# A change to a kernel

A Trainium2 kernel in raw Bass. Each change is traced through the code before it is run; then its result is given, and at the end why.

## The inputs

The reference program's inputs, by name, type and shape:

~~~text
x: float32 [1250, 512]
src: int32 [21250]
dst: int32 [21250]
edge_attr_64: float32 [21250, 64]
edge_type_32: int32 [21250]
edge_weight1: float32 [21250, 1]
L0_gnn_bases: float32 [8, 512, 512]
L0_gnn_w_comp: float32 [32, 8]
L0_gnn_h_bias: float32 [512]
L1_gnn_W1: float32 [1088, 512]
L1_gnn_b1: float32 [512]
L1_gnn_W2: float32 [512, 512]
L1_gnn_b2: float32 [512]
L1_gnn_W3: float32 [1024, 512]
L1_gnn_b3: float32 [512]
L1_gnn_W4: float32 [512, 512]
L1_gnn_b4: float32 [512]
L1_gnn_gamma: float32 [512]
L1_gnn_beta: float32 [512]
~~~

## The kernel

This version passes the check below. Parts that the changes do not touch are left out, as marked.

~~~python
from contextlib import ExitStack
import concourse.bass as bass
from concourse import mybir
F32 = mybir.dt.float32
F32R = mybir.dt.float32r
I32 = mybir.dt.int32
ALU = mybir.AluOpType
ACT = mybir.ActivationFunctionType
AX_X = mybir.AxisListType.X
P = 128
N = 1250
E = 21250
D = 512
KC = D // P
ED = 64
R = 32
NB = 8
NP = 125
NT = N // NP
NP_CUTS = (slice(0, 112), slice(112, NP))
TG = 4
GROUPS = -(-E // (P * TG * 2)) * 2
T = GROUPS * TG
# ... lines 24 to 26 left out
WN = 16
WINDOWS = -(-N // WN)
NPAD = N + WN
BR = ED
ROWS = 8
BANKS = 8
QT = P // R
TQ = T // QT
# ... lines 35 to 46 stand in the diff
def carrier(eng, turns):
    return lambda: eng.sem_inc(turns, 1)
def gnn_kernel(nc, x, src_t, dst_t, dst_e, etype, norm_t, edge_attr, bases, w_comp, h_bias, w1, b1,
               w2, b2, w3, b3, w4, b4, gamma, beta, out):
    h0_rows = nc.dram_tensor("h0_rows", [N, D], F32, kind="Internal").ap()
    xa_rows = nc.dram_tensor("xa_rows", [N, D], F32, kind="Internal").ap()
    xb_parts = nc.dram_tensor("xb_parts", [NPAD, 2, D], F32, kind="Internal").ap()
    by_tile = "(t p) f -> p t f"
    x_v = x.rearrange(by_tile, p=NP)
    out_v = out.rearrange(by_tile, p=NP)
    h0_v = h0_rows.rearrange(by_tile, p=NP)
    xa_v = xa_rows.rearrange(by_tile, p=NP)
    xb_v = xb_parts[0:N, :, :].rearrange("(t p) h f -> p t h f", p=NP)
    with ExitStack() as whole:
        def sbuf(stack, name, shape, dt=F32):
            return stack.enter_context(nc.sbuf_tensor(name, shape, dt))
        def psum(stack, name, shape):
            return stack.enter_context(nc.psum_tensor(name, shape, F32))
        def sem(stack, name):
            return stack.enter_context(nc.semaphore(name))
        src_idx = sbuf(whole, "src_idx", [P, T], I32)
        dst_idx = sbuf(whole, "dst_idx", [P, T], I32)
        dst_row = sbuf(whole, "dst_row", [P, T], I32)
        dst_rel = sbuf(whole, "dst_rel", [P, T + ROWS])
        wide = sbuf(whole, "wide", [1, 1], I32)
        win_node = sbuf(whole, "win_node", [P, T])
        iota = sbuf(whole, "iota", [P, WN])
        ident = sbuf(whole, "ident", [P, P])
        x1 = sbuf(whole, "x1", [NP, NT, D])
        layer0 = whole.enter_context(ExitStack())
        coef = sbuf(layer0, "coef", [P, T + ROWS, NB])
        with ExitStack() as st:
# ... lines 79 to 83 left out
            with ExitStack() as types:
# ... lines 85 to 88 left out
        with ExitStack() as st:
            G = sbuf(st, "G", [P, KC, NB, NPAD])
            with ExitStack() as st2:
                layer0_stages(nc, st2, sbuf, psum, sem, G, first_parts, x1, src_idx, dst_idx, dst_row,
                              dst_rel, win_node, coef, iota, ident, wide, src_t, dst_t, norm_t, etype,
                              w_comp, x_v, h0_v, h0_rows, bases, h_bias)
# ... lines 95 to 101 stand in the diff
                w2_lo = sbuf(edge_st, "w2_lo", [P, KC, D], F32R)
                wc_hi = sbuf(edge_st, "wc_hi", [P, D], F32R)
# ... lines 104 to 118 stand in the diff
    ROUNDS = 2
    TR = NT // ROUNDS
    W = TR * NP
    pieces = NB * KC
    with ExitStack() as scatter:
        rows = sbuf(scatter, "rows", [P, ROWS, D])
# ... lines 125 to 155 left out
    mv = temp(at, NT * 2, NP).rearrange("p (t k) -> p t k", k=2)
# ... lines 157 to 168 left out
    ps = psum(st, "l0_ps", [P, BANKS, 512])
# ... lines 170 to 195 left out
    rows_in = [sem(st, f"rows_in{i}") for i in range(ROWS)]
# ... lines 197 to 236 left out
    def products(eng, q, bank):
        for c in range(KC):
            mm = eng.matmul(ps[:, bank, c * NB * WN:(c + 1) * NB * WN],
# ... lines 240 to 251 left out
    with nc.Block() as block:
        @block.sync
        def _(eng):
# ... lines 255 to 277 left out
        def _(eng):
# ... lines 279 to 415 left out
        def _(eng):
# ... lines 417 to 433 left out
            def normalise(i):
                own = slice(2 * i, 2 * i + 2)
# ... lines 436 to 441 left out
            def coefs(k):
# ... lines 443 to 448 left out
                own = coef[:, g0 * QT:g1 * QT, :]
# ... lines 450 to 533 left out
            general = eng.value_load(wide[0:1, 0:1], min_val=0, max_val=1)
            with eng.If(general == 0):
                starts = [eng.alloc_register(f"l0_start{k}") for k in range(TG)]
                eng.sem_inc(added, BANKS)
                def turns(i0, i1, build=True):
                    with eng.Fori(i0, i1, 1) as i:
                        for half in range(2):
                            t0 = ROWS * i + half * TG
# ... lines 542 to 580 left out
            def low_parts(g):
                s = g % 2
                eng.wait_ge(hi_at, 2 * g + 1)
                eng.tensor_tensor(wb_lo[:, s, :], wb[:, s, :], wb_hi[:, s, :].bitcast(F32),
                                  ALU.subtract).then_inc(lo_at, 1)
                eng.wait_ge(hi_at, 2 * g + 2)
                eng.tensor_tensor(g_lo[:, s, :], g_part(*divmod(g, pieces)), g_hi[:, s, :].bitcast(F32),
                                  ALU.subtract).then_inc(lo_at, 1)
            for r in range(ROUNDS):
# ... lines 590 to 595 left out
                for k in range(TR):
                    own = x1[:, r * TR + k, :]
# ... lines 598 to 614 stand in the diff
    std = sbuf(st, "std1", [NP, NT])
# ... lines 616 to 618 left out
    rows_b = sbuf(st, "rows_b", [NP, 2, D])
    parts_b = sbuf(st, "parts_b", [NP, 2, 2, D], F32R)
    pad_b = sbuf(st, "pad_b", [WN, 2, D], F32R)
    tp = psum(st, "tp1", [P, 2, D])
    ps = psum(st, "ab_ps", [P, 4, D])
    w1_in = [sem(st, f"w1_in{a}") for a in range(2)]
    b1_in = sem(st, "b1_in")
    edge_in = sem(st, "edge_in")
    edge_hi = sem(st, "edge_hi")
# ... lines 628 to 631 left out
    h_at = sem(st, "h1_at")
# ... lines 633 to 639 stand in the diff
    ab_at = sem(st, "ab_at")
# ... lines 641 to 644 left out
    by_chunk = "p (c n) -> p c n"
    with nc.Block() as block:
        @block.sync
        def _(eng):
            for a in range(2):
                eng.dma_start(w1ab[:, a * KC:(a + 1) * KC, :],
                              w1[a * D:(a + 1) * D, :].rearrange("(c p) n -> p c n", p=P))\
                    .then_inc(w1_in[a], 16)
# ... lines 653 to 663 stand in the diff
                eng.wait_ge(ab_at, 2 * t + 1)
                for own in NP_CUTS:
                    eng.dma_start(xa_v[own, t, :], rows_a[own, t % 2, :]).then_inc(ab_out[t % 2], 16)
                eng.wait_ge(parts_at, 2 * t + 2)
                for own in NP_CUTS:
                    eng.dma_start(xb_v[own, t, :, :], parts_b[own, t % 2, :, :].bitcast(F32))\
# ... lines 670 to 674 left out
        def _(eng):
            def h_part(t):
                eng.tensor_scalar(h1[:, t, :], x1[:, t, :], mv[:, t, 0:1], rstd[:, t:t + 1],
                                  ALU.subtract, ALU.mult).then_inc(norm_at, 1)
                eng.wait_ge(norm_at, 2 + t)
# ... lines 680 to 689 stand in the diff
                if t >= 2:
                    eng.wait_ge(ab_out[t % 2], 64 * (t // 2))
                eng.tensor_copy(rows_a[:, t % 2, :], ps[0:NP, 2 * (t % 2), :]).then_inc(ab_at, 1)
                wait(eng, parts_at, 2 * (t - 1))
                eng.tensor_tensor(rows_b[:, t % 2, :], ps[0:NP, 2 * (t % 2) + 1, :], b1b[:, :],
                                  ALU.add).then_inc(ab_at, 1)
                eng.wait_ge(parts_at, 2 * t + 1)
                eng.tensor_tensor(parts_b[:, t % 2, 1, :], rows_b[:, t % 2, :],
                                  parts_b[:, t % 2, 0, :].bitcast(F32), ALU.subtract)\
                    .then_inc(parts_at, 1)
            eng.memset(eps[:, :], EPS).then_inc(eps_at, 1)
            for t in range(NT):
                eng.bn_stats(stats[:, t, :], x1[:, t, :]).then_inc(stat, 1)
            for t in range(NT):
                eng.wait_ge(stat, t + 1)
                eng.bn_aggr(mv[:, t, :], stats[:, t, :]).then_inc(stat, 1)
# ... lines 706 to 710 left out
            for n in range(CH):
                eng.wait_ge(w1_hi_at, n + 1)
                eng.tensor_tensor(w1_lo[:, n, :], w1ab[:, n, :], w1_hi[:, n, :].bitcast(F32),
                                  ALU.subtract).then_inc(w1_lo_at, 1)
# ... lines 715 to 722 left out
            for t in range(NT):
# ... lines 724 to 726 left out
                    ht_low(t + 1)
# ... lines 728 to 742 stand in the diff
                eng.wait_ge(ab_at, 2 * t + 2)
                if t >= 2:
                    eng.wait_ge(ab_out[t % 2], 64 * (t // 2))
                eng.activation(parts_b[:, t % 2, 0, :], rows_b[:, t % 2, :], ACT.Copy)\
                    .then_inc(parts_at, 1)
            for n in range(CH):
                if n % KC == 0:
                    eng.wait_ge(w1_in[n // KC], 16)
                eng.activation(w1_hi[:, n, :], w1ab[:, n, :], ACT.Copy).then_inc(w1_hi_at, 1)
                if n == KC - 1:
                    eng.wait_ge(stat, 2 * NT)
                    eng.wait_ge(eps_at, 1)
                    eng.activation(std[:, :], mv[:, :, 1:2].squeeze(2), ACT.Sqrt, bias=eps[:, :])\
                        .then_inc(std_at, 1)
# ... lines 757 to 778 stand in the diff
                mm.then_inc(tp_done, 1)
            transposes(0)
# ... lines 781 to 787 stand in the diff
                    for c in range(KC):
                        n = a * KC + c
                        if t == 0:
# ... lines 791 to 810 stand in the diff
    dst_b = sbuf(st, "dst_b", [P, 2, TG * P], I32)
    one = sbuf(st, "one", [P, 2, TG, WN])
    idx_b = sbuf(st, "idx_b", [P, 1], I32)
    pz1 = psum(st, "pz1", [P, 2, D])
    pt = psum(st, "pt", [P, 2, D])
    pz2 = psum(st, "pz2", [P, 2, D])
    pg = psum(st, "pg", [P, 2, D])
# ... lines 818 to 846 left out
    g_one = sem(st, "g_one")
# ... lines 848 to 856 stand in the diff
        return 2 * TG * i + TG * d + k
    def count(i, d, per=16):
        return per * i + per * (d // 2 + 1)
    def steps(eng, step, first, last):
        lo, hi = 3, GROUPS - 4
        hi -= (hi - lo + 1) % 2
        for j in range(first, lo):
            step(0, j, j)
        with eng.Fori(0, (hi - lo + 1) // 2, 1) as i:
            for p in range(2):
                step(i, lo + p, None)
        for j in range(hi + 1, last + 1):
            step(0, j, j)
    def there(j, d):
        return j is None or 0 <= j + d < GROUPS
    def pe_program(eng, general):
        carry = carrier(eng, pe_turns)
        def edge_products(i, d, k):
# ... lines 875 to 879 left out
            wait(eng, z1_at, tile(i, d, k) - 1)
# ... lines 881 to 883 left out
            rows = ED if general else BR + 2 * WN
            eng.matmul(pz1[:, k % 2, :], ea_n[0:rows, s, k * P:(k + 1) * P], wx[0:rows, k, :],
                       start=False, stop=True).then_inc(z1_mm, 1)
        def transposes(i, d, k):
# ... lines 888 to 890 left out
            for c in range(KC):
                mm = eng.transpose(pt[:, k % 2, c * P:(c + 1) * P],
                                   U1[:, d % 2, k * D + c * P:k * D + (c + 1) * P], ident[:, :])
            mm.then_inc(t_mm, 1)
        def hidden_products(i, d, k):
# ... lines 896 to 898 left out
            for c in range(KC):
                for part, w in ((h_hi, w2_hi), (h_hi, w2_lo), (h_lo, w2_hi)):
                    mm = eng.matmul(pz2[:, k % 2, :], part[:, k % 2, c * P:(c + 1) * P], w[:, c, :],
# ... lines 902 to 904 left out
        def window_products(s, k):
            for c in range(KC):
                mm = eng.matmul(pg[:, k % 2, c * WN:(c + 1) * WN], U2[:, s, k * D + c * P:k * D + (c + 1) * P],
# ... lines 908 to 922 left out
        def plain_step(i, d, j):
# ... lines 924 to 931 left out
        def step(i, d, j):
            if there(j, 0):
                hidden_products(i, d, 1)
            if there(j, -2):
                sum_products(i, d - 2, 0)
                sum_products(i, d - 2, 1)
            if there(j, 3):
                edge_products(i, d + 3, 0)
            if there(j, 0):
                hidden_products(i, d, 2)
            if there(j, -2):
                sum_products(i, d - 2, 2)
            if there(j, 1):
                transposes(i, d + 1, 0)
                transposes(i, d + 1, 1)
            if there(j, 3):
                edge_products(i, d + 3, 1)
            if there(j, 0):
                hidden_products(i, d, 3)
            if there(j, -2):
                sum_products(i, d - 2, 3)
            if there(j, 1):
                hidden_products(i, d + 1, 0)
            if there(j, 3):
                edge_products(i, d + 3, 2)
            if there(j, 1):
                transposes(i, d + 1, 2)
            if there(j, 3):
# ... lines 960 to 966 stand in the diff
            eng.wait_ge(z1_at, tile(i, d, TG))
            wait(eng, t_mm, tile(i, d - 1, 0))
            eng.activation(U1[:, d % 2, :], X[:, d % 2, :], ACT.Sigmoid, scale=-1.0).then_inc(sig1, 1)
        def sigmoid_2(i, d):
            eng.wait_ge(z2_at, tile(i, d, TG))
            wait(eng, sum_mm, tile(i, d - 1, 0))
# ... lines 973 to 980 left out
        def hi_part(i, d, k):
            t = tile(i, d, k)
            eng.wait_ge(t_mm, t + 1)
            wait(eng, z2_mm, t - 1)
            eng.activation(h_hi[:, k % 2, :], pt[:, k % 2, :], ACT.Identity).then_inc(hi_at, 1)
        def plain_step(i, d, j):
# ... lines 987 to 995 left out
        def step(i, d, j):
            if there(j, -2):
                arc(U2, i, d - 2, sig2, arc2)
            if there(j, 0):
                hi_part(i, d, 1)
            if there(j, -2):
                sine(U2, i, d - 2, arc2, sin2)
            if there(j, 1):
                arc(U1, i, d + 1, sig1, arc1)
            if there(j, 0):
                hi_part(i, d, 2)
            if there(j, 1):
                sine(U1, i, d + 1, arc1, sin1)
            if there(j, -1):
                sigmoid_2(i, d - 1)
            if there(j, 0):
                hi_part(i, d, 3)
            if there(j, 2):
                sigmoid_1(i, d + 2)
            if there(j, 1):
                hi_part(i, d + 1, 0)
        steps(eng, plain_step if general else step, -2, GROUPS + 1)
    def dve_program(eng, general):
# ... lines 1019 to 1031 left out
        def preactivation(i, d, k):
# ... lines 1033 to 1037 left out
            own = X[:, d % 2, k * D:(k + 1) * D]
# ... lines 1039 to 1065 left out
        def sum_up(i, d, k):
# ... lines 1067 to 1073 left out
            else:
                eng.wait_ge(g_at, t * WINDOWS + 1)
                eng.tensor_copy(node[:, :], dst_idx[:, bass.ds(t, 1)]).then_inc(g_node, 1)
                with eng.Fori(0, WINDOWS, 1) as w:
                    n = t * WINDOWS + w
                    eng.wait_ge(g_node, n + t + 1)
                    eng.tensor_scalar(one[:, s, k, :], iota[:, :], node[:, :], None,
                                      ALU.is_equal).then_inc(g_one, 1)
                    eng.wait_ge(g_one, n + 1)
                    eng.tensor_scalar(node[:, :], node[:, :], -float(WN), None, ALU.add)\
                        .then_inc(g_node, 1)
# ... lines 1085 to 1090 stand in the diff
                for k in range(TG):
                    preactivation(i, d, k)
                times(U1, X, i, d, sin1, hid)
# ... lines 1094 to 1099 left out
        def step(i, d, j):
            if there(j, -2):
                eng.reg_load(starts, dst_row[0:1, bass.ds(tile(i, d - 2, 0), TG)])
            if there(j, 0):
                lo_part(i, d, 1)
            if there(j, 2):
                preactivation(i, d + 2, 0)
                preactivation(i, d + 2, 1)
            if there(j, 3):
                window_rows(i, d + 3)
            if there(j, 2):
                preactivation(i, d + 2, 2)
            if there(j, -2):
                times(U2, X2, i, d - 2, sin2, msg)
            if there(j, 2):
                preactivation(i, d + 2, 3)
            if there(j, 0):
                lo_part(i, d, 2)
# ... lines 1118 to 1123 stand in the diff
                lo_part(i, d, 3)
                second_preactivation(i, d, 1)
            if there(j, -2):
                sum_up(i, d - 2, 1)
            if there(j, 0):
                second_preactivation(i, d, 2)
            if there(j, 1):
                lo_part(i, d + 1, 0)
            if there(j, -1):
                one_hots(i, d - 1)
            if there(j, 0):
                second_preactivation(i, d, 3)
            if there(j, -2):
# ... lines 1137 to 1143 stand in the diff
        def rows_of_edges(i, d):
            s = d % 2
            if d >= 2:
                eng.wait_ge(a_in[s], count(i, d - 2, 64))
            wait(eng, hid, grp(i, d) - 1)
            for k in range(TG):
                t = tile(i, d, k)
                eng.indirect_dma_start(X[:, s, k * D:(k + 1) * D], None, xa_rows,
                                       bass.IndirectOffsetOnAxis(ap=src_idx[:, t:t + 1], axis=0))\
                    .then_inc(a_in[s], 16)
            if general:
                add_rows_of_nodes(i, d)
        def add_rows_of_nodes(i, d):
            s = d % 2
            eng.wait_ge(a_in[s], count(i, d, 64))
            for k in range(TG):
                t = tile(i, d, k)
                eng.tensor_copy(idx_b[:, :], dst_row[:, bass.ds(t, 1)]).then_inc(ib_at, 1)
# ... lines 1162 to 1167 left out
                own = X[:, s, k * D:(k + 1) * D]
                for h in range(2):
                    eng.tensor_tensor(own, own, XB[:, h, :], ALU.add).then_inc(xb_at, 1)
                    eng.wait_ge(xb_at, 2 * t + h + 1)
            eng.sem_inc(x_at, 1)
        def left_sides(i, d):
            s = d % 2
            eng.wait_ge(ea_in[s], count(i, d, 48))
            wait(eng, z1_mm, tile(i, d - 1, 0))
# ... lines 1177 to 1179 left out
            eng.tensor_tensor(ea_hl[0:ED, s, :], ea[0:ED, s, :], ea_n[0:ED, s, :].bitcast(F32),
                              ALU.subtract).then_inc(ea_at, 1)
        def step(i, d):
            rows_of_edges(i, d)
            left_sides(i, d + 1)
        rows_of_edges(0, 0)
        left_sides(0, 0)
# ... lines 1187 to 1192 stand in the diff
        with eng.If(general == 0):
            program(eng, 0)
        with eng.Else():
            program(eng, 1)
    with nc.Block() as block:
        @block.sync
        def _(eng):
            starts = [eng.alloc_register(f"wx_start{k}") for k in range(TG)]
            def attributes(i, d):
                s = d % 2
                wait(eng, ea_at, 3 * grp(i, d - 1))
                wait(eng, hot_at, grp(i, d - 1))
# ... lines 1205 to 1210 left out
            def windows(i, d):
                eng.reg_load(starts, dst_row[0:1, bass.ds(tile(i, d, 0), TG)])
                for k in range(TG):
                    wait(eng, z1_mm, tile(i, d - 1, k) + 1)
# ... lines 1215 to 1227 left out
        def _(eng):
            branch(eng, pool_program)
        @block.tensor
        def _(eng):
            branch(eng, pe_program)
        @block.scalar
        def _(eng):
            branch(eng, act_program)
# ... lines 1236 to 1252 stand in the diff
    ut_lo = sbuf(st, "ut_lo", [P, 2, D], F32R)
    stats = sbuf(st, "stats2", [NP, NT, 6])
    mv = sbuf(st, "mv2", [NP, NT, 2])
# ... lines 1256 to 1258 left out
    p3 = psum(st, "p3", [P, 4, D])
    pt = psum(st, "pt3", [P, 2, D])
    p4 = psum(st, "p4", [P, 2, D])
    w3_in = [sem(st, f"w3_in{c}") for c in range(KC)]
    w4_in = sem(st, "w4_in")
    w_hi_at = sem(st, "w34_hi_at")
# ... lines 1265 to 1271 stand in the diff
    s_at = sem(st, "s_at")
    quarter = sbuf(st, "quarter3", [NP, 1])
# ... lines 1274 to 1276 left out
    tp = sem(st, "tp3")
# ... lines 1278 to 1286 left out
    f1 = sem(st, "f1")
    f2 = sem(st, "f2")
    f3 = sem(st, "f3")
    stored = sem(st, "stored")
    def slot(t):
# ... lines 1292 to 1299 stand in the diff
    with nc.Block() as block:
        @block.sync
# ... lines 1302 to 1311 stand in the diff
                    eng.dma_start(out_v[own, t, :], x1[own, t, :]).then_inc(stored, 16)
            eng.wait_ge(stored, 32 * NT)
        @block.tensor
        def _(eng):
            def first(g):
                if g >= 2:
# ... lines 1318 to 1331 stand in the diff
                for t in turns[g]:
                    s, i = slot(t)
                    wait(eng, ut_lo_at, t - 1)
                    for c in range(KC):
                        mm = eng.transpose(pt[:, t % 2, c * P:c * P + NP],
                                           U[:, s, i, c * P:(c + 1) * P], ident[0:NP, 0:NP])
                    mm.then_inc(tp, 1)
                for t in turns[g]:
                    eng.wait_ge(ut_lo_at, t + 1)
                    wait(eng, y_a, t - 1)
                    for c in range(KC):
                        for n, (u, w) in enumerate(((ut_hi, w4_hi), (ut_hi, w4_lo), (ut_lo, w4_hi))):
                            mm = eng.matmul(p4[0:NP, t % 2, :], u[:, t % 2, c * P:c * P + NP],
                                            w[:, c, :], start=(c == 0 and n == 0),
                                            stop=(c == KC - 1 and n == 2))
                    mm.then_inc(mm4, 1)
            first(0)
            for g in range(len(turns)):
                if g + 1 < len(turns):
                    first(g + 1)
                if g == 0:
                    eng.wait_ge(w_lo_at, KC + 1)
# ... lines 1354 to 1360 stand in the diff
            def deviations(t0, t1):
                eng.wait_ge(aggr, t1)
                eng.activation(std[:, t0:t1], mv[:, t0:t1, 1:2].squeeze(2), ACT.Sqrt,
                               bias=eps[:, :]).then_inc(std_at, 1)
            def input_high(t):
# ... lines 1366 to 1383 stand in the diff
                eng.wait_ge(z_at, tiles[-1] + 1)
                if g >= 2:
                    eng.wait_ge(tp, turns[g - 2][-1] + 1)
                eng.activation(tiles_of(U, g), tiles_of(Z, g), ACT.Sigmoid, scale=-1.0)\
# ... lines 1388 to 1396 left out
                for t in tiles:
                    eng.wait_ge(tp, t + 1)
                    wait(eng, mm4, t - 1)
                    eng.activation(ut_hi[:, t % 2, :].rearrange(view, c=KC)[:, :, 0:NP],
                                   pt[:, t % 2, :].rearrange(view, c=KC)[:, :, 0:NP], ACT.Identity)\
# ... lines 1402 to 1405 left out
        @block.gpsimd
        def _(eng):
# ... lines 1408 to 1421 stand in the diff
                for t in turns[g]:
                    eng.wait_ge(mm4, t + 1)
# ... lines 1424 to 1430 stand in the diff
            def aggregate(t0, t1):
                for t in range(t0, t1):
                    eng.wait_ge(stat, t + 1)
                    eng.bn_aggr(mv[:, t, :], stats[:, t, :]).then_inc(aggr, 1)
            def inverse(batch, t0, t1):
                eng.wait_ge(std_at, batch + 1)
                eng.reciprocal(rstd[:, t0:t1], std[:, t0:t1]).then_inc(r_at, 1)
# ... lines 1438 to 1444 stand in the diff
                    eng.scalar_tensor_tensor(x1[:, t, :], h1[:, t, :], rstd[:, t:t + 1], x1[:, t, :],
                                             ALU.mult, ALU.add).then_inc(f3, 1)
            eng.memset(quarter[:, :], HALF_PI).then_inc(eps_at, 1)
# ... lines 1448 to 1460 stand in the diff
                    s, i = slot(t)
# ... lines 1462 to 1468 stand in the diff
                    .then_inc(u_at, 1)
# ... lines 1470 to 1478 left out
                for t in tiles:
                    eng.wait_ge(ut_at, t + 1)
                    eng.tensor_tensor(ut_lo[:, t % 2, :].rearrange(view, c=KC)[:, :, 0:NP],
                                      pt[:, t % 2, :].rearrange(view, c=KC)[:, :, 0:NP],
                                      ut_hi[:, t % 2, :].rearrange(view, c=KC)[:, :, 0:NP]
                                      .bitcast(F32), ALU.subtract).then_inc(ut_lo_at, 1)
# ... lines 1485 to 1519 left out
~~~

## The check

Each version is built for the chip and then run in the instruction-level simulator with its race detector on. The run must end, and the outputs must be finite and agree with the reference within bounds. A version can fail by a data race, a semaphore race, a deadlock, NaN or inf, wrong values, a read of memory that it has not written, or a refusal by the build. The simulator fills memory that was never written with NaN and refuses most reads of bytes that still belong to an earlier tile.

## Change 1, to the kernel above

~~~diff
--- before.py
+++ after.py
@@ -35,12 +35,25 @@
 TCH = 21
 CHUNKS = TQ // TCH
 HALF = 512 // (QT * NB)
+Z3_EARLY = 2
 HALF_PI = 1.5707963267948966
 EPS = 1e-5
 CELLS = KC * NB * NPAD
 H0_AT = CELLS - NT * D
 ET_AT = H0_AT - TQ * P
 TEMP_AT = ET_AT - P - 2 * R - 4 * 512 - 1024
+def first_half_products(eng, first_half, t, acc):
+    ht_hi, ht_lo, w3a_hi, w3a_lo, _, _, z3_mm, _ = first_half
+    for c in range(KC):
+        own = slice(c * P, c * P + NP)
+        for i, (h, w) in enumerate(((ht_hi, w3a_hi), (ht_hi, w3a_lo), (ht_lo, w3a_hi))):
+            mm = eng.matmul(acc, h[:, t, own], w[:, c, :], start=(c == 0 and i == 0),
+                            stop=(c == KC - 1 and i == 2))
+    mm.then_inc(z3_mm, 1)
+def first_half_rows(eng, first_half, t, acc):
+    b3b, z3a, z3_mm, z3_at = first_half[4:]
+    eng.wait_ge(z3_mm, t + 1)
+    eng.tensor_tensor(z3a[:, t, :], acc, b3b[:, :], ALU.add).then_inc(z3_at, 1)
 def wait(eng, sem, value):
     if not (isinstance(value, int) and value <= 0):
         eng.wait_ge(sem, value)
@@ -95,7 +108,9 @@
         layer0.close()
         with ExitStack() as st:
             h1 = sbuf(st, "h1", [NP, NT, D])
-            h1t = sbuf(st, "h1t", [P, KC, N])
+            z3a = sbuf(st, "z3a", [NP, NT, D])
+            with ExitStack() as early:
+                ht_lo = sbuf(early, "ht_lo", [P, NT, D], F32R)
             aggt = sbuf(st, "aggt", [P, KC, NPAD])
             with ExitStack() as edge_st:
                 w2_hi = sbuf(edge_st, "w2_hi", [P, KC, D], F32R)
@@ -104,15 +119,24 @@
                 wx = sbuf(edge_st, "wx", [P, TG, D], F32R)
                 b2b = sbuf(edge_st, "b2b", [P, D])
                 edge_weights = (w2_hi, w2_lo, wc_hi, wx, b2b)
+                z3_mm = sem(edge_st, "z3_mm")
+                z3_at = sem(edge_st, "z3_at")
+                with ExitStack() as early:
+                    ht_hi = sbuf(early, "ht_hi", [P, NT, D], F32R)
+                    w3a_hi = sbuf(early, "w3a_hi", [P, KC, D], F32R)
+                    w3a_lo = sbuf(early, "w3a_lo", [P, KC, D], F32R)
+                    b3b = sbuf(early, "b3b", [NP, D])
+                    first_half = (ht_hi, ht_lo, w3a_hi, w3a_lo, b3b, z3a, z3_mm, z3_at)
+                    with ExitStack() as st2:
+                        node_products(nc, st2, sbuf, psum, sem, x1, h1, first_half, edge_weights,
+                                      ident, w1, b1, w2, b2, w3, b3, xa_v, xb_v, xb_parts)
                 with ExitStack() as st2:
-                    node_products(nc, st2, sbuf, psum, sem, x1, h1, h1t, aggt, edge_weights, ident,
-                                  w1, b1, w2, b2, xa_v, xb_v, xb_parts)
-                with ExitStack() as st2:
-                    edge_mlp(nc, st2, sbuf, psum, sem, aggt, edge_weights, xa_rows, xb_parts,
-                             edge_attr, src_idx, dst_idx, dst_e, dst_row, dst_rel, win_node, iota, ident, wide)
+                    edge_mlp(nc, st2, sbuf, psum, sem, aggt, edge_weights, first_half, xa_rows,
+                             xb_parts, edge_attr, src_idx, dst_idx, dst_e, dst_row, dst_rel,
+                             win_node, iota, ident, wide)
             with ExitStack() as st2:
-                node_mlp(nc, st2, sbuf, psum, sem, x1, h1, h1t, aggt, ident, w3, b3, w4, b4, gamma,
-                         beta, out_v)
+                node_mlp(nc, st2, sbuf, psum, sem, x1, h1, z3a, aggt, ident, w3, w4, b4, gamma, beta,
+                         out_v)
 def layer0_stages(nc, st, sbuf, psum, sem, G, first_parts, x1, src_idx, dst_idx, dst_row, dst_rel,
                   win_node, coef, iota, ident, wide, src_t, dst_t, norm_t, etype, w_comp, x_v, h0_v,
                   h0_rows, bases, h_bias):
@@ -598,17 +622,15 @@
                     eng.tensor_tensor(own, own, b_ps[0:NP, k, :], ALU.add).then_inc(got, 1)
                 if r + 1 < ROUNDS:
                     low_parts((r + 1) * pieces + 1)
-def node_products(nc, st, sbuf, psum, sem, x1, h1, h1t, aggt, edge_weights, ident, w1, b1, w2, b2,
-                  xa_v, xb_v, xb_parts):
+def node_products(nc, st, sbuf, psum, sem, x1, h1, first_half, edge_weights, ident, w1, b1, w2, b2,
+                  w3, b3, xa_v, xb_v, xb_parts):
     w2_hi, w2_lo, wc_hi, wx, b2b = edge_weights
+    ht_hi, ht_lo, w3a_hi, w3a_lo, b3b, z3a, z3_mm, z3_at = first_half
     CH = 2 * KC
     w1ab = sbuf(st, "w1ab", [P, CH, D])
     w1_hi = sbuf(st, "w1_hi", [P, CH, D], F32R)
     w1_lo = sbuf(st, "w1_lo", [P, CH, D], F32R)
-    raw2 = sbuf(st, "raw2", [P, KC, D])
     rawc = sbuf(st, "rawc", [P, D])
-    ht_hi = sbuf(st, "ht_hi", [P, 2, D], F32R)
-    ht_lo = sbuf(st, "ht_lo", [P, 2, D], F32R)
     b1b = sbuf(st, "b1b", [NP, D])
     stats = sbuf(st, "stats1", [NP, NT, 6])
     mv = sbuf(st, "mv1", [NP, NT, 2])
@@ -633,7 +655,9 @@
     w1_hi_at = sem(st, "w1_hi_at")
     w1_lo_at = sem(st, "w1_lo_at")
     tp_done = sem(st, "tp1_done")
-    ht_at = sem(st, "h1t_at")
+    w3a_in = sem(st, "w3a_in")
+    w3a_hi_at = sem(st, "w3a_hi_at")
+    w3a_lo_at = sem(st, "w3a_lo_at")
     ht_hi_at = sem(st, "ht_hi_at")
     ht_lo_at = sem(st, "ht_lo_at")
     ab_mm = sem(st, "ab_mm")
@@ -653,11 +677,18 @@
             for own in NP_CUTS:
                 eng.dma_start(b1b[own, :], b1.partition_broadcast(own.stop - own.start))\
                     .then_inc(b1_in, 16)
-            eng.dma_start(raw2[:, :, :], w2.rearrange("(c p) n -> p c n", p=P)).then_inc(edge_in, 16)
             eng.dma_start(b2b[:, :], b2.partition_broadcast(P)).then_inc(edge_in, 16)
             for half in range(2):
                 eng.dma_start(rawc[half * ED:(half + 1) * ED, :], w1[2 * D:2 * D + ED, :])\
                     .then_inc(edge_in, 16)
+            for own in NP_CUTS:
+                eng.dma_start(b3b[own, :], b3.partition_broadcast(own.stop - own.start))\
+                    .then_inc(w3a_in, 16)
+            eng.wait_ge(w1_lo_at, KC)
+            eng.dma_start(w1ab[:, 0:KC, :], w3[0:D, :].rearrange("(c p) n -> p c n", p=P))\
+                .then_inc(w3a_in, 16)
+            eng.wait_ge(w1_lo_at, CH)
+            eng.dma_start(w1ab[:, KC:CH, :], w2.rearrange("(c p) n -> p c n", p=P)).then_inc(edge_in, 16)
             eng.wait_ge(pad_at, 2)
             eng.dma_start(xb_parts[N:NPAD, :, :], pad_b[:, :, :].bitcast(F32)).then_inc(pad_out, 16)
             for t in range(NT):
@@ -680,10 +711,9 @@
                 eng.tensor_scalar(h1[:, t, :], h1[:, t, :], 0.0, None, ALU.max).then_inc(h_at, 1)
             def ht_low(t):
                 eng.wait_ge(ht_hi_at, t + 1)
-                wait(eng, ab_mm, 2 * (t - 1))
-                eng.tensor_tensor(ht_lo[:, t % 2, :].rearrange(by_chunk, c=KC)[:, :, 0:NP],
-                                  h1t[:, :, t * NP:(t + 1) * NP],
-                                  ht_hi[:, t % 2, :].rearrange(by_chunk, c=KC)[:, :, 0:NP].bitcast(F32),
+                eng.tensor_tensor(ht_lo[:, t, :].rearrange(by_chunk, c=KC)[:, :, 0:NP],
+                                  tp[:, t % 2, :].rearrange(by_chunk, c=KC)[:, :, 0:NP],
+                                  ht_hi[:, t, :].rearrange(by_chunk, c=KC)[:, :, 0:NP].bitcast(F32),
                                   ALU.subtract).then_inc(ht_lo_at, 1)
             def rows_of(t):
                 eng.wait_ge(ab_mm, 2 * t + 2)
@@ -728,15 +758,20 @@
                 rows_of(t)
                 if t == 4:
                     eng.wait_ge(edge_hi, 2)
-                    eng.tensor_tensor(w2_lo[:, :, :], raw2[:, :, :], w2_hi[:, :, :].bitcast(F32),
+                    eng.tensor_tensor(w2_lo[:, :, :], w1ab[:, KC:CH, :], w2_hi[:, :, :].bitcast(F32),
                                       ALU.subtract)
                 if t == 6:
                     for k in range(TG):
                         eng.tensor_tensor(wx[0:ED, k, :], rawc[0:ED, :],
                                           wc_hi[0:ED, :].bitcast(F32), ALU.subtract)
+            for q in range(Z3_EARLY):
+                first_half_rows(eng, first_half, q, ps[0:NP, q, :])
         @block.gpsimd
         def _(eng):
-            eng.memset(aggt[:, :, :].rearrange("p c n -> p (c n)"), 0.0)
+            eng.wait_ge(w3a_hi_at, 1)
+            for c in range(KC):
+                eng.tensor_tensor(w3a_lo[:, c, :], w1ab[:, c, :], w3a_hi[:, c, :].bitcast(F32),
+                                  ALU.subtract).then_inc(w3a_lo_at, 1)
         @block.scalar
         def _(eng):
             def high_part(t):
@@ -757,22 +792,23 @@
             for t in range(NT):
                 eng.wait_ge(tp_done, t + 1)
                 view = tp[:, t % 2, :].rearrange(by_chunk, c=KC)[:, :, 0:NP]
-                wait(eng, ab_mm, 2 * (t - 1))
-                eng.activation(ht_hi[:, t % 2, :].rearrange(by_chunk, c=KC)[:, :, 0:NP], view,
-                               ACT.Copy).then_inc(ht_at, 1)
-                eng.activation(h1t[:, :, t * NP:(t + 1) * NP], view, ACT.Copy).then_inc(ht_hi_at, 1)
+                eng.activation(ht_hi[:, t, :].rearrange(by_chunk, c=KC)[:, :, 0:NP], view,
+                               ACT.Copy).then_inc(ht_hi_at, 1)
                 if t > 0:
                     high_part(t - 1)
                 if t == 2:
                     eng.wait_ge(edge_in, 64)
-                    eng.activation(w2_hi[:, :, :], raw2[:, :, :], ACT.Copy).then_inc(edge_hi, 1)
+                    eng.activation(w2_hi[:, :, :], w1ab[:, KC:CH, :], ACT.Copy).then_inc(edge_hi, 1)
                     eng.activation(wc_hi[:, :], rawc[:, :], ACT.Copy).then_inc(edge_hi, 1)
+                if t == 4:
+                    eng.wait_ge(w3a_in, 48)
+                    eng.activation(w3a_hi[:, :, :], w1ab[:, 0:KC, :], ACT.Copy).then_inc(w3a_hi_at, 1)
             high_part(NT - 1)
         @block.tensor
         def _(eng):
             def transposes(t):
                 eng.wait_ge(h_at, t + 1)
-                wait(eng, ht_hi_at, t - 1)
+                wait(eng, ht_lo_at, t - 1)
                 for c in range(KC):
                     mm = eng.transpose(tp[:, t % 2, c * P:c * P + NP], h1[:, t, c * P:(c + 1) * P],
                                        ident[0:NP, 0:NP])
@@ -781,7 +817,6 @@
             for t in range(NT):
                 if t + 1 < NT:
                     transposes(t + 1)
-                eng.wait_ge(ht_at, t + 1)
                 eng.wait_ge(ht_lo_at, t + 1)
                 wait(eng, ab_at, 2 * (t - 1))
                 for a in range(2):
@@ -791,20 +826,25 @@
                             eng.wait_ge(w1_lo_at, n + 1)
                         for i, (h, w) in enumerate(((ht_hi, w1_hi), (ht_hi, w1_lo), (ht_lo, w1_hi))):
                             mm = eng.matmul(ps[0:NP, 2 * (t % 2) + a, :],
-                                            h[:, t % 2, c * P:c * P + NP], w[:, n, :],
+                                            h[:, t, c * P:c * P + NP], w[:, n, :],
                                             start=(c == 0 and i == 0), stop=(c == KC - 1 and i == 2))
                     mm.then_inc(ab_mm, 1)
-def edge_mlp(nc, st, sbuf, psum, sem, aggt, edge_weights, xa_rows, xb_parts, edge_attr, src_idx,
-             dst_idx, dst_e, dst_row, dst_rel, win_node, iota, ident, wide):
+            eng.wait_ge(w3a_lo_at, KC)
+            for q in range(Z3_EARLY):
+                eng.wait_ge(ab_at, 2 * (NT - 1 + q // 2))
+                first_half_products(eng, first_half, q, ps[0:NP, q, :])
+def edge_mlp(nc, st, sbuf, psum, sem, aggt, edge_weights, first_half, xa_rows, xb_parts, edge_attr,
+             src_idx, dst_idx, dst_e, dst_row, dst_rel, win_node, iota, ident, wide):
     w2_hi, w2_lo, wc_hi, wx, b2b = edge_weights
     GF = TG * D
-    X = sbuf(st, "X", [P, 2, GF])
-    XB = sbuf(st, "XB", [P, 2, D])
-    U1 = sbuf(st, "U1", [P, 2, GF])
+    z3_at = first_half[-1]
     X2 = sbuf(st, "X2", [P, 2, GF])
     U2 = sbuf(st, "U2", [P, 2, GF])
     h_hi = sbuf(st, "h_hi", [P, 2, D], F32R)
     h_lo = sbuf(st, "h_lo", [P, 2, D], F32R)
+    X = sbuf(st, "X", [P, 2, GF])
+    XB = sbuf(st, "XB", [P, 2, D])
+    U1 = sbuf(st, "U1", [P, 2, GF])
     ea = sbuf(st, "ea", [P, 2, TG * P])
     ea_hl = sbuf(st, "ea_hl", [P, 2, TG * P], F32R)
     ea_n = sbuf(st, "ea_n", [P, 2, TG * P], F32R)
@@ -848,9 +888,12 @@
     g_mm = sem(st, "g_mm")
     g_at = sem(st, "g_at")
     g_node = sem(st, "g_node")
+    agg_zero = sem(st, "agg_zero")
     pool_turns = sem(st, "l1_pool_turns")
     pe_turns = sem(st, "l1_pe_turns")
     node = sbuf(st, "l1_node", [P, 1])
+    def first_half_acc(t):
+        return (pz2 if t in (4, 5) else pg)[0:NP, t % 2, :]
     def grp(i, d):
         return 2 * i + d
     def tile(i, d, k):
@@ -960,7 +1003,25 @@
                 edge_products(i, d + 3, 3)
             if there(j, 1):
                 transposes(i, d + 1, 3)
-        steps(eng, plain_step if general else step, -3, GROUPS + 1)
+        def third_products(t0, t1):
+            for t in range(t0, t1):
+                wait(eng, z3_at, t - 1 if t > 5 else t - 3)
+                first_half_products(eng, first_half, t, first_half_acc(t))
+        third_products(Z3_EARLY, 5)
+        if general:
+            third_products(5, NT)
+            eng.wait_ge(z3_at, NT)
+            steps(eng, plain_step, -3, GROUPS + 1)
+        else:
+            step(0, -3, -3)
+            third_products(5, 6)
+            step(0, -2, -2)
+            third_products(6, 8)
+            step(0, -1, -1)
+            third_products(8, NT)
+            step(0, 0, 0)
+            eng.wait_ge(z3_at, NT)
+            steps(eng, step, 1, GROUPS + 1)
     def act_program(eng, general):
         eng.wait_ge(quarter_at, 1)
         def sigmoid_1(i, d):
@@ -1085,6 +1146,9 @@
                     eng.wait_ge(g_mm, n + 1)
                     add_window(k, w * WN).then_inc(g_at, 1)
                 eng.sem_inc(sum_mm, 1)
+        def third_rows(t0, t1):
+            for t in range(t0, t1):
+                first_half_rows(eng, first_half, t, first_half_acc(t))
         def plain_step(i, d, j):
             if there(j, 0):
                 window_rows(i, d)
@@ -1118,6 +1182,8 @@
                 second_preactivation(i, d, 0)
             if there(j, -2):
                 sum_up(i, d - 2, 0)
+            if j == -1:
+                third_rows(6, 8)
             if there(j, 1):
                 times(U1, X, i, d + 1, sin1, hid)
             if there(j, 0):
@@ -1137,7 +1203,21 @@
                 sum_up(i, d - 2, 2)
                 sum_up(i, d - 2, 3)
         eng.sem_inc(g_at if general else sum_at, 1 if general else 2)
-        steps(eng, plain_step if general else step, -4, GROUPS + 1)
+        if general:
+            third_rows(Z3_EARLY, NT)
+            eng.wait_ge(agg_zero, 1)
+            steps(eng, plain_step, -4, GROUPS + 1)
+        else:
+            step(0, -4, -4)
+            step(0, -3, -3)
+            third_rows(Z3_EARLY, 5)
+            step(0, -2, -2)
+            third_rows(5, 6)
+            step(0, -1, -1)
+            step(0, 0, 0)
+            third_rows(8, NT)
+            eng.wait_ge(agg_zero, 1)
+            steps(eng, step, 1, GROUPS + 1)
     def pool_program(eng, general):
         carry = carrier(eng, pool_turns)
         xb_rows = xb_parts.rearrange("n h f -> n (h f)")
@@ -1187,6 +1267,9 @@
         left_sides(0, 1)
         for d in range(1, GROUPS - 1):
             step(0, d)
+            if d == 2:
+                eng.wait_ge(first_half[-2], NT)
+                eng.memset(aggt[:, :, :].rearrange("p c n -> p (c n)"), 0.0).then_inc(agg_zero, 1)
         rows_of_edges(0, GROUPS - 1)
     def branch(eng, program):
         general = eng.value_load(wide[0:1, 0:1], min_val=0, max_val=1)
@@ -1236,17 +1319,17 @@
         @block.vector
         def _(eng):
             branch(eng, dve_program)
-def node_mlp(nc, st, sbuf, psum, sem, x1, h1, h1t, aggt, ident, w3, b3, w4, b4, gamma, beta, out_v):
+def node_mlp(nc, st, sbuf, psum, sem, x1, h1, z3a, aggt, ident, w3, w4, b4, gamma, beta, out_v):
     turns = [(t, t + 1) for t in range(0, NT - 2, 2)] + [(NT - 2,), (NT - 1,)]
     NORM_A = 6
     raw = sbuf(st, "raw34", [P, 2 * KC, D])
-    w3_hi = sbuf(st, "w3_hi", [P, 2 * KC, D], F32R)
-    w3_lo = sbuf(st, "w3_lo", [P, 2 * KC, D], F32R)
+    w3_hi = sbuf(st, "w3_hi", [P, KC, D], F32R)
+    w3_lo = sbuf(st, "w3_lo", [P, KC, D], F32R)
     w4_hi = sbuf(st, "w4_hi", [P, KC, D], F32R)
     w4_lo = sbuf(st, "w4_lo", [P, KC, D], F32R)
-    in_hi = sbuf(st, "in_hi", [P, 2, 2 * KC, NP], F32R)
-    in_lo = sbuf(st, "in_lo", [P, 2, 2 * KC, NP], F32R)
-    rows = sbuf(st, "rows5", [NP, 4, D])
+    in_hi = sbuf(st, "in_hi", [P, 2, KC, NP], F32R)
+    in_lo = sbuf(st, "in_lo", [P, 2, KC, NP], F32R)
+    rows = sbuf(st, "rows5", [NP, 3, D])
     Z = sbuf(st, "Z", [NP, 2, 2, D])
     U = sbuf(st, "U", [NP, 2, 2, D])
     ut_hi = sbuf(st, "ut_hi", [P, 2, D], F32R)
@@ -1265,7 +1348,7 @@
     w_lo_at = sem(st, "w34_lo_at")
     in_hi_at = sem(st, "in_hi_at")
     in_lo_at = sem(st, "in_lo_at")
-    rows_in = [sem(st, f"rows5_in{n}") for n in range(4)]
+    rows_in = [sem(st, f"rows5_in{n}") for n in range(3)]
     eps_at = sem(st, "eps2_at")
     mm3 = sem(st, "mm3")
     z_at = sem(st, "z_at")
@@ -1292,8 +1375,6 @@
         for g, tiles in enumerate(turns):
             if t in tiles:
                 return g % 2, tiles.index(t)
-    def input_part(buf, t, c0):
-        return buf[:, t % 2, c0:c0 + KC, :]
     view = "p (c n) -> p c n"
     def tiles_of(buf, g):
         return buf[:, g % 2, 0:len(turns[g]), :]
@@ -1302,10 +1383,9 @@
         def _(eng):
             w3_v = w3.rearrange("(c p) n -> p c n", p=P)
             for c in range(KC):
-                eng.dma_start(raw[:, 2 * c:2 * c + 2, :], w3_v[:, 2 * c:2 * c + 2, :])\
+                eng.dma_start(raw[:, c, :], w3_v[:, KC + c, :])\
                     .then_inc(w3_in[c], 16)
-            eng.wait_ge(w_lo_at, 2)
-            eng.dma_start(raw[:, 0:KC, :], w4.rearrange("(c p) n -> p c n", p=P)).then_inc(w4_in, 16)
+            eng.dma_start(raw[:, KC:2 * KC, :], w4.rearrange("(c p) n -> p c n", p=P)).then_inc(w4_in, 16)
             for t in range(NT):
                 eng.wait_ge(f3, t + 1)
                 for own in NP_CUTS:
@@ -1318,14 +1398,14 @@
                     eng.wait_ge(z_at, turns[g - 2][-1] + 1)
                 for t in turns[g]:
                     s, i = slot(t)
-                    eng.wait_ge(in_lo_at, 2 * t + 2)
-                    for c in range(2 * KC):
-                        if t == 0 and c % 2 == 0:
-                            eng.wait_ge(w_lo_at, c // 2 + 1)
+                    eng.wait_ge(in_lo_at, t + 1)
+                    for c in range(KC):
+                        if t == 0:
+                            eng.wait_ge(w_lo_at, c + 1)
                         for n, (h, w) in enumerate(((in_hi, w3_hi), (in_hi, w3_lo), (in_lo, w3_hi))):
                             mm = eng.matmul(p3[0:NP, 2 * s + i, :], h[:, t % 2, c, :], w[:, c, :],
                                             start=(c == 0 and n == 0),
-                                            stop=(c == 2 * KC - 1 and n == 2))
+                                            stop=(c == KC - 1 and n == 2))
                     mm.then_inc(mm3, 1)
             def second(g):
                 eng.wait_ge(u_at, g + 1)
@@ -1354,7 +1434,7 @@
                 second(g)
         @block.scalar
         def _(eng):
-            for n, v in enumerate((b3, b4, gamma, beta)):
+            for n, v in enumerate((b4, gamma, beta)):
                 for own in NP_CUTS:
                     eng.dma_start(rows[own, n, :], v.partition_broadcast(own.stop - own.start))\
                         .then_inc(rows_in[n], 16)
@@ -1366,18 +1446,17 @@
                 if t < NT:
                     wait(eng, mm3, t - 1)
                     nodes = slice(t * NP, (t + 1) * NP)
-                    for c0, source in ((0, h1t), (KC, aggt)):
-                        eng.activation(input_part(in_hi, t, c0), source[:, :, nodes], ACT.Identity)\
-                            .then_inc(in_hi_at, 1)
+                    eng.activation(in_hi[:, t % 2, :, :], aggt[:, :, nodes], ACT.Identity)\
+                        .then_inc(in_hi_at, 1)
             input_high(0)
             for c in range(KC):
                 eng.wait_ge(w3_in[c], 16)
-                eng.activation(w3_hi[:, 2 * c:2 * c + 2, :], raw[:, 2 * c:2 * c + 2, :], ACT.Identity)\
+                eng.activation(w3_hi[:, c, :], raw[:, c, :], ACT.Identity)\
                     .then_inc(w_hi_at, 1)
             input_high(1)
             input_high(2)
             eng.wait_ge(w4_in, 16)
-            eng.activation(w4_hi[:, :, :], raw[:, 0:KC, :], ACT.Identity).then_inc(w_hi_at, 1)
+            eng.activation(w4_hi[:, :, :], raw[:, KC:2 * KC, :], ACT.Identity).then_inc(w_hi_at, 1)
             input_high(3)
             eng.wait_ge(eps_at, 2)
             for g, tiles in enumerate(turns):
@@ -1408,14 +1487,13 @@
             for t in range(NT):
                 wait(eng, mm3, t - 1)
                 nodes = slice(t * NP, (t + 1) * NP)
-                for n, (c0, source) in enumerate(((0, h1t), (KC, aggt))):
-                    eng.wait_ge(in_hi_at, 2 * t + n + 1)
-                    eng.tensor_tensor(input_part(in_lo, t, c0), source[:, :, nodes],
-                                      input_part(in_hi, t, c0).bitcast(F32), ALU.subtract)\
-                        .then_inc(in_lo_at, 1)
+                eng.wait_ge(in_hi_at, t + 1)
+                eng.tensor_tensor(in_lo[:, t % 2, :, :], aggt[:, :, nodes],
+                                  in_hi[:, t % 2, :, :].bitcast(F32), ALU.subtract)\
+                    .then_inc(in_lo_at, 1)
                 if t == 0:
-                    eng.wait_ge(rows_in[3], 32)
-                eng.tensor_tensor(x1[:, t, :], x1[:, t, :], rows[:, 3, :], ALU.add).then_inc(f1, 1)
+                    eng.wait_ge(rows_in[2], 32)
+                eng.tensor_tensor(x1[:, t, :], x1[:, t, :], rows[:, 2, :], ALU.add).then_inc(f1, 1)
         @block.vector
         def _(eng):
             def y_part(g):
@@ -1424,7 +1502,7 @@
                     eng.tensor_tensor(h1[:, t, :], h1[:, t, :], p4[0:NP, t % 2, :], ALU.add)\
                         .then_inc(y_a, 1)
                     eng.wait_ge(y_a, t + 1)
-                    eng.tensor_tensor(h1[:, t, :], h1[:, t, :], rows[:, 1, :], ALU.add)\
+                    eng.tensor_tensor(h1[:, t, :], h1[:, t, :], rows[:, 0, :], ALU.add)\
                         .then_inc(y_at, 1)
                     eng.wait_ge(y_at, t + 1)
                     eng.bn_stats(stats[:, t, :], h1[:, t, :]).then_inc(stat, 1)
@@ -1438,7 +1516,7 @@
                 eng.wait_ge(r_at, batch + 1)
             def normalise(t0, t1):
                 for t in range(t0, t1):
-                    eng.scalar_tensor_tensor(h1[:, t, :], h1[:, t, :], mv[:, t, 0:1], rows[:, 2, :],
+                    eng.scalar_tensor_tensor(h1[:, t, :], h1[:, t, :], mv[:, t, 0:1], rows[:, 1, :],
                                              ALU.subtract, ALU.mult).then_inc(f2, 1)
                     eng.wait_ge(f2, t + 1)
                     eng.wait_ge(f1, t + 1)
@@ -1448,13 +1526,13 @@
             eng.memset(eps[:, :], EPS).then_inc(eps_at, 1)
             for c in range(KC):
                 eng.wait_ge(w_hi_at, c + 1)
-                eng.tensor_tensor(w3_lo[:, 2 * c:2 * c + 2, :], raw[:, 2 * c:2 * c + 2, :],
-                                  w3_hi[:, 2 * c:2 * c + 2, :].bitcast(F32), ALU.subtract)\
+                eng.tensor_tensor(w3_lo[:, c, :], raw[:, c, :], w3_hi[:, c, :].bitcast(F32),
+                                  ALU.subtract)\
                     .then_inc(w_lo_at, 1)
             eng.wait_ge(w_hi_at, KC + 1)
-            eng.tensor_tensor(w4_lo[:, :, :], raw[:, 0:KC, :], w4_hi[:, :, :].bitcast(F32),
+            eng.tensor_tensor(w4_lo[:, :, :], raw[:, KC:2 * KC, :], w4_hi[:, :, :].bitcast(F32),
                               ALU.subtract).then_inc(w_lo_at, 1)
-            for n in range(4):
+            for n in range(3):
                 eng.wait_ge(rows_in[n], 32)
             for g, tiles in enumerate(turns):
                 for t in tiles:
@@ -1462,7 +1540,7 @@
                     eng.wait_ge(mm3, t + 1)
                     if g >= 2:
                         eng.wait_ge(u_at, g - 1)
-                    eng.tensor_tensor(Z[:, s, i, :], p3[0:NP, 2 * s + i, :], rows[:, 0, :], ALU.add)\
+                    eng.tensor_tensor(Z[:, s, i, :], p3[0:NP, 2 * s + i, :], z3a[:, t, :], ALU.add)\
                         .then_inc(z_at, 1)
                 eng.wait_ge(t_at, g + 1)
                 eng.tensor_tensor(tiles_of(U, g), tiles_of(U, g), tiles_of(Z, g), ALU.mult)\
~~~

### Trace

1. Hunks in order.
- Constants and helpers: `Z3_EARLY = 2`, `first_half_products`, `first_half_rows`, on `ht_hi/ht_lo`, `w3a_*`, `z3_mm`, `z3_at`.
- Top level: `h1t` goes; `z3a` comes; `ht_lo` is allocated and released before `aggt`. `ht_hi`, `w3a_hi`, `w3a_lo`, `b3b` are released before `edge_mlp` allocates.
- `node_products`: `ht_*` indexed by full `t`; `w1ab` reused for w3 and w2; `w3a_lo` on gpsimd; two early products in `ps`.
- `edge_mlp`: allocation order becomes X2, U2, h_hi, h_lo, X, XB, U1; PE and DVE get products and rows for tiles 2 to 9 in `pg` and `pz2`; Pool zeroes `aggt`.
- `node_mlp`: half of w3, three `rows`, `z3a` replaces b3 in `Z`.

2. Reuse of `w1ab` in `node_products`. SP waits `w1_lo_at >= KC` before loading w3 into chunks 0 to 3. DVE increments `w1_lo_at` after reading `w1ab[:, n]`, having waited on `w1_hi_at`, so both readers are done. Chunks 4 to 7 wait for `CH`. ACT waits `w3a_in >= 48`, which is two b3b DMAs plus the w3 DMA, the full count. `edge_in` is b2b, two rawc and w2, 64. These close.

3. `tp`. ACT reads it, then `ht_low(t)` reads it after `ht_hi_at >= t+1`. PE refills slot t%2 after `ht_lo_at >= t-1`, when tile t-2 has been read by both. ACT and DVE reads of one bank are ordered by `ht_hi_at`, so there is no bank collision.

4. Early products: q=0 and q=1 wait `ab_at >= 18`, meaning rows of t=8 are out of banks 0 and 1. Tile 9 uses banks 2 and 3. DVE adds after `z3_mm >= q+1`. This is ordered.

5. PSUM in `edge_mlp`. Tiles 2,3 use pg 0,1; 4,5 use pz2 0,1; 6 to 9 use pg again. Tile 6 waits `z3_at >= 5`, past row 2; tile 8 waits `z3_at >= 7`, which covers row 6. `hidden_products(0,0,0)` writes pz2 bank 0 at j=-1, and DVE took row 4 before its step -2. The banks hold up.

6. Could the new waits deadlock? PE before step 0 needs z3_at 8 for tile 9; DVE gives rows 6,7 inside step(0,-1) after `second_preactivation` conditions that are false at j=-1. Pool's memset waits `z3_mm >= 10`, given before PE's step 0, and DVE waits `agg_zero` only before step 1. No cycle shows in the printed lines.

7. Does `ht_lo` fit under `aggt`? ht_lo is 10*512*4 = 20480 bytes per partition. aggt is 4*1266*4 = 20256. If stack allocation places them at the same start, as the nested stacks imply, ht_lo runs 224 bytes past aggt into `w2_hi`, the next allocation. Those bytes are ht_lo tile 9, columns 456 to 511, of which 456 to 508 are written. ACT writes `w2_hi` at t==2; DVE writes ht_lo tile 9 later, after its `edge_hi` wait at t==4. So w2_hi chunk 0, columns 0 to 52, ends up holding low parts of h, in an ordered way. That spoils `w2_hi`. Allocation rounding is not printed; only rounding up to 256 bytes or more would hide it.

8. The second overlay, from one start S. The early set is ht_hi [0, 20480), w3a_hi [20480, 28672), w3a_lo [28672, 36864), b3b [36864, 38912). In `edge_mlp`: X2 [0, 16384), U2 [16384, 32768), h_hi [32768, 36864), h_lo [36864, 40960), X from 40960. The prefetched X is clear of the early set. X2 tile 0, first written after z2_mm 1, covers ht_hi tile 0, whose product ran in the previous block. That much is safe.

9. But h_hi lies on w3a_lo chunks 2 and 3: `h_hi[:, 0]` at 32768 is chunk 2, `h_hi[:, 1]` at 34816 is chunk 3. h_lo slot 0 is b3b. When is each last read? On the general == 0 path, PE runs step(0,-1), then `third_products(8, NT)`, which reads all chunks of w3a_lo for tiles 8 and 9. DVE reads b3b in `third_rows(8, NT)` after step(0, 0).

10. When is h_hi first written? PE step(0,-1) issues `transposes(i, d + 1, ...)` for group 0, raising t_mm, and `hidden_products(0,0,0)`. ACT step -1 runs `hi_part(i, d + 1, 0)`, which waits t_mm >= 1; `wait(eng, z2_mm, t - 1)` is -1 and drops out. It writes `h_hi[:, 0]`. PE's hidden product needs this data before it moves on, so chunk 2 of w3a_lo is already replaced when tiles 8 and 9 are computed. That one is ordered, but wrong.

11. ACT step 0 starts with `hi_part(i, d, 1)`: t=1, waits `t_mm >= 2`, and the z2_mm wait is for 0, dropped. The second transpose set is in PE step -1, issued before `third_products(8, NT)`. The third is too, so the write to `h_hi[:, 0]` by `hi_part(i, d, 2)`, which waits `t_mm >= 3` and `z2_mm >= 1`, can land while PE reads w3a_lo chunk 2 for tile 8 or 9. Does another ACT wait cover it? `sigmoid_1(0, 1)` in step -1 waits z1_at 8, fed by group 1, issued by PE in step -2. `arc` and `sine` at j=-1 concern group 0. None of these requires z3_mm. No semaphore orders ACT after the later products.

12. The DVE side: `lo_part(i, d + 1, 0)` in step -1 writes `h_lo[:, 0]` over b3b, then rows 8 and 9 add b3b, so they come out wrong. Both are on DVE, and its wait on `z3_mm` orders them, since PE raises `z3_mm` for tiles 8 and 9 only after the hidden product that needs `h_lo[:, 0]`. PE's own release of w3a_lo is in no semaphore that ACT waits for. A top-down allocator keeps the same extents from S and still overlaps w3a_lo with h_hi. The general path runs all third products before its steps, but the fast path is the ordinary one.

13. `node_mlp`: raw chunks 0 to 3 take w3 rows KC+c, chunks 4 to 7 take w4; the w4 DMA no longer overwrites anything. `in_lo_at >= t+1`, `in_hi_at >= t+1` and row indices 0,1,2 match b4, gamma, beta. `z3a` was written in earlier blocks. Nothing here fails.

14. Weighing: three overlays overwrite data that is still to be read (w2_hi, w3a_lo chunk 2, b3b). The ACT write of `h_hi[:, 0]` by `hi_part(i, d, 2)` against the PE reads of w3a_lo chunk 2 for tiles 8 and 9 has no ordering on any schedule. The forecast is a data race in SBUF in the edge phase, with wrong values as the second possibility.

Verdict before the run: it fails with a data race (chance of passing: 7 in 100).

### Result

The version was refused by the build.

~~~text
AssertionError: ran out of SBUF while allocating tensor rows_b (dt.float32[125, 2, 512]); need 4096B, have 1696B (base=227648, top=229344)
  line 1595, in kernel: gnn_kernel(nc, *args)
  line 131, in gnn_kernel: node_products(nc, st2, sbuf, psum, sem, x1, h1, first_half, edge_weights,
  line 641, in node_products: rows_b = sbuf(st, "rows_b", [NP, 2, D])
  line 75, in sbuf: return stack.enter_context(nc.sbuf_tensor(name, shape, dt))
~~~

## Trying a fix

`rows_b` needs 4096 bytes and has 229344 - 227648 = 1696; `parts_b` (8192) and `pad_b` (4096) follow, so 14688 are missing. The change makes `ht_hi` 20480 bytes and adds `w3a_hi`, `w3a_lo` and `b3b` (18432) below `node_products`; dropping `raw2` and overlaying `ht_lo` recover too little. A repair must supply 14688. Tiles 2 to 9 of `z3a` are idle in that block and hold exactly `w1ab`'s 16384, so `w1ab` becomes a view there. Hidden behind it: trace steps 7 and 9 to 12 (`ht_lo` over `w2_hi`; `h_hi` and `h_lo` over `w3a_lo` and `b3b`), mended by 56 spare floats and by finishing tiles 8 and 9 earlier. If `general`, DVE awaits `agg_zero` while Pool awaits `hid`: a deadlock, also mended.

~~~diff
--- before.py
+++ after.py
@@ -54,5 +54,5 @@
     b3b, z3a, z3_mm, z3_at = first_half[4:]
     eng.wait_ge(z3_mm, t + 1)
-    eng.tensor_tensor(z3a[:, t, :], acc, b3b[:, :], ALU.add).then_inc(z3_at, 1)
+    eng.tensor_tensor(z3a[0:NP, t, :], acc, b3b[:, :], ALU.add).then_inc(z3_at, 1)
 def wait(eng, sem, value):
     if not (isinstance(value, int) and value <= 0):
@@ -109,8 +109,9 @@
         with ExitStack() as st:
             h1 = sbuf(st, "h1", [NP, NT, D])
-            z3a = sbuf(st, "z3a", [NP, NT, D])
+            z3a = sbuf(st, "z3a", [P, NT, D])
             with ExitStack() as early:
                 ht_lo = sbuf(early, "ht_lo", [P, NT, D], F32R)
             aggt = sbuf(st, "aggt", [P, KC, NPAD])
+            sbuf(st, "aggt_end", [P, NT * D - KC * NPAD])
             with ExitStack() as edge_st:
                 w2_hi = sbuf(edge_st, "w2_hi", [P, KC, D], F32R)
@@ -628,5 +629,5 @@
     ht_hi, ht_lo, w3a_hi, w3a_lo, b3b, z3a, z3_mm, z3_at = first_half
     CH = 2 * KC
-    w1ab = sbuf(st, "w1ab", [P, CH, D])
+    w1ab = z3a[:, Z3_EARLY:Z3_EARLY + CH, :]
     w1_hi = sbuf(st, "w1_hi", [P, CH, D], F32R)
     w1_lo = sbuf(st, "w1_lo", [P, CH, D], F32R)
@@ -1017,9 +1018,8 @@
             third_products(5, 6)
             step(0, -2, -2)
-            third_products(6, 8)
+            third_products(6, NT)
+            eng.wait_ge(z3_at, NT)
             step(0, -1, -1)
-            third_products(8, NT)
             step(0, 0, 0)
-            eng.wait_ge(z3_at, NT)
             steps(eng, step, 1, GROUPS + 1)
     def act_program(eng, general):
@@ -1184,5 +1184,5 @@
                 sum_up(i, d - 2, 0)
             if j == -1:
-                third_rows(6, 8)
+                third_rows(6, NT)
             if there(j, 1):
                 times(U1, X, i, d + 1, sin1, hid)
@@ -1216,5 +1216,4 @@
             step(0, -1, -1)
             step(0, 0, 0)
-            third_rows(8, NT)
             eng.wait_ge(agg_zero, 1)
             steps(eng, step, 1, GROUPS + 1)
@@ -1263,4 +1262,9 @@
             rows_of_edges(i, d)
             left_sides(i, d + 1)
+        def zero_sums():
+            eng.wait_ge(first_half[-2], NT)
+            eng.memset(aggt[:, :, :].rearrange("p c n -> p (c n)"), 0.0).then_inc(agg_zero, 1)
+        if general:
+            zero_sums()
         rows_of_edges(0, 0)
         left_sides(0, 0)
@@ -1268,7 +1272,6 @@
         for d in range(1, GROUPS - 1):
             step(0, d)
-            if d == 2:
-                eng.wait_ge(first_half[-2], NT)
-                eng.memset(aggt[:, :, :].rearrange("p c n -> p (c n)"), 0.0).then_inc(agg_zero, 1)
+            if d == 2 and not general:
+                zero_sums()
         rows_of_edges(0, GROUPS - 1)
     def branch(eng, program):
@@ -1541,5 +1544,5 @@
                     if g >= 2:
                         eng.wait_ge(u_at, g - 1)
-                    eng.tensor_tensor(Z[:, s, i, :], p3[0:NP, 2 * s + i, :], z3a[:, t, :], ALU.add)\
+                    eng.tensor_tensor(Z[:, s, i, :], p3[0:NP, 2 * s + i, :], z3a[0:NP, t, :], ALU.add)\
                         .then_inc(z_at, 1)
                 eng.wait_ge(t_at, g + 1)
~~~

The view frees 16384 bytes and the spare tensor takes 224, leaving 1472 after `pad_b`. The printed edge tensors come to about 226000, under 229344. Before PE step -1, all of `w3a_lo` and `b3b` has been read, so `t_mm` and `hi_at` order the writes of `h_hi` and `h_lo`. DVE reaches rows 6 to 9 needing only PE step -2. Risks are left-out lines, slices of a view, and the reuse of released tensors that the change itself relies on. A pass is more likely than not. Chance of passing: 66 in 100.

The patched version passed the check.

The run confirms that the patched version builds and passes; it was not run on a chip. It cures the refusal. "needing only PE step -2" is false: rows 6 to 9 also need `third_products(6, NT)`. That `h_lo` waits on `hi_at` was guessed from left-out lines. The printed edge tensors alone add up to 209292 B; "about 226000" is reached only with the 16 KiB of DMA-descriptor scratch counted as well. Tiles 8 and 9 no longer run between PE's steps -1 and 0, and PE now waits for all ten rows before its step -1. The overlay and `general` hunks were not tested alone. `Z3_EARLY` cannot grow: `w1ab` ends at `NT`.

## Why change 1 failed

All SBUF tensors live at one allocation must fit below the top, as the message shows; the Trainium skill's SBUF page gives about 208 KiB usable, which is the 224 KiB of a partition less 16 KiB of DMA-descriptor scratch. On these figures `node_products` before the change had 8320 B left. The change's full count also includes `z3a` (20480 B) in and `h1t` (20000 B) out: 59392 B added, 36384 B removed, a net 23008 B.

On a chip. The build refuses this version, so no program exists and nothing reaches a chip.

The trace in hindsight. No step formed an SBUF total. Step 1 noted "`h1t` goes; `z3a` comes" without bytes, and steps 7 and 8 computed sizes only for overlays. Step 14 then ranked runtime faults first, assuming that the kernel builds. The printed buffers live in `node_products`, with `rows_b`, `parts_b` and `pad_b`, already add up to 223244 B. That is more than 10,000 B above the usable about 208 KiB, before the omitted lines.

Step 6 saw no cycle because it followed the fast path. On the general path DVE waits `agg_zero >= 1` before its first step, while Pool reaches the `aggt` memset only after `step(0, 2)`, whose `rows_of_edges(0, 2)` waits `hid >= 1`. The printed increment of `hid` on that path is in DVE's `plain_step`, so the two would wait for each other. The failing version never ran, so no run showed this.

The overlays of steps 7 and 9 to 12 are separate faults that the refusal hid. They follow from the printed order and sizes if allocations are packed, and no run showed them either. In the patched version `aggt_end` keeps `ht_lo` off `w2_hi`. PE finishes every third product and waits `z3_at >= NT` before its step -1, so the first transposes that let ACT write `h_hi` come after the last reads of `w3a_lo` and `b3b`.

To carry over. When a change makes per-tile buffers full-length and keeps more of them alive in a phase, add up every tensor live at that phase's deepest allocation and compare with the usable SBUF before studying any ordering.
